# A change to a kernel

A Trainium2 kernel in raw Bass. Each change is traced through the code before it is run; then its result is given, and at the end why.

## The inputs

From the reference program:

~~~python
kernel_name = 'mk_audio_tower_d2_tok_audfeat256_r4_e47ce2'
~~~

The reference program's inputs, by name, type and shape:

~~~text
x: float32 [32, 512, 128]
L0_tok_kernel: float32 [3, 128, 64]
L0_tok_bias: float32 [64]
L0_tok_beta: float32 [64]
L0_tok_moving_mean: float32 [64]
L0_tok_moving_var: float32 [64]
L0_attn_Q: float32 [8, 32, 64]
L0_attn_K: float32 [8, 32, 64]
L0_attn_VO: float32 [8, 64, 64]
L0_ffn_W1: float32 [64, 256]
L0_ffn_b1: float32 [256]
L0_ffn_Wg: float32 [256, 8]
L0_ffn_bg: float32 [8]
L0_ffn_Wd: float32 [8, 256, 64]
L0_ffn_bd: float32 [8, 64]
L1_attn_Wq: float32 [64, 64]
L1_attn_Wk: float32 [64, 64]
L1_attn_Wv: float32 [64, 64]
L1_attn_Wo: float32 [64, 64]
L1_ffn_router_w1: float32 [64, 32]
L1_ffn_router_b1: float32 [32]
L1_ffn_router_w2: float32 [32, 6]
L1_ffn_router_b2: float32 [6]
L1_ffn_expert_w1: float32 [6, 64, 64]
L1_ffn_expert_b1: float32 [6, 64]
L1_ffn_expert_w2: float32 [6, 64, 64]
L1_ffn_expert_b2: float32 [6, 64]
L1_ffn_expert_w3: float32 [6, 64, 64]
L1_ffn_expert_b3: float32 [6, 64]
~~~

## The kernel

This version passes the check below. Parts that the changes do not touch are left out, as marked.

~~~python
import concourse.bass as bass
import concourse.mybir as mybir
from contextlib import ExitStack
F32 = mybir.dt.float32
F16 = mybir.dt.float16
BF16 = mybir.dt.bfloat16
I32 = mybir.dt.int32
ALU = mybir.AluOpType
ACT = mybir.ActivationFunctionType
AX = mybir.AxisListType.X
P = 128
B, T_IN, C_IN = 32, 512, 128
TAPS, D = 3, 64
T = T_IN - TAPS + 1
NB = T_IN // P
H0, R0 = 8, 32
PAIRS = H0 // 2
HID, E0 = 256, 8
HB = HID // P
E1, RH = 6, 32
EP = E1 // 2
SLOTS = H0 * NB
TAIL = T - (NB - 1) * P
XS, WS = 64.0, 256.0
ZS = 1.0 / 128.0
ONE = 512.0
LIN = XS * WS
LOGIT = LIN * ZS * XS
LN_EPS, BN_EPS = 1e-5, 1e-3
TINY = 1e-30
W_HID, W_Z, W_V, W_R, W_E = 0, HID, HID + D, HID + 2 * D, HID + 2 * D + RH
W_ALL = W_E + E1 * D
SEGMENTS = [(W_HID, W_Z), (W_Z, W_V), (W_V, W_R), (W_R, W_E), (W_E, W_ALL)]
SG_HID, SG_Z, SG_V, SG_R, SG_E = range(H0, H0 + 5)
N_SG = H0 + 5
R_D, R_3, R_G, R_L = 0, E0 * D, E0 * D + E1 * D, E0 * D + E1 * D + NB * E0
R_ALL = R_L + NB * E1
LAG = {"front": 0, "attn": 1, "mid": 2, "late": 3}
STEPS = B + max(LAG.values())
TURNS = [
# ... lines 41 to 59 left out
    (22, "mid", "y", 1), (22, "late", "e2", 1),
    (23, "front", "z", 1), (23, "attn", "shift", 7),
    (24, "mid", "y", 2),
    (25, "mid", "y", 3), (25, "late", "e2", 2),
    (26, "late", "o", 0),
    (27, "front", "z", 2), (27, "front", "shift", 0),
    (28, "late", "o", 1),
    (29, "late", "o", 2),
# ... lines 68 to 73 stand in the diff
Y_SLOTS = [slot for slot, _, what, _ in TURNS if what == "y"]
O_SLOTS = [slot for slot, _, what, _ in TURNS if what == "o"]
def begun(b):
# ... lines 77 to 80 left out
    def __init__(self, sem, per, unit=1):
        self.sem, self.per, self.unit = sem, per, unit
# ... lines 83 to 89 left out
class Chain:
    def __init__(self, sem, per):
        self.sem, self.per, self.n = sem, per, 0
    def link(self, eng, b, ins):
        ins.then_inc(self.sem, 1)
        self.n += 1
        eng.wait_ge(self.sem, b * self.per + self.n)
# ... lines 97 to 99 left out
def tower(nc, x, kern, bias, beta, mean, var, Q, K, VO, W1, b1, Wg, bg, Wd, bd, Wq, Wk, Wv, Wo,
          rw1, rb1, rw2, rb2, ew1, eb1, ew2, eb2, ew3, eb3, out):
    ctx = ExitStack()
    with ctx:
        def sb(name, shape, dt=F32):
            return ctx.enter_context(nc.sbuf_tensor(name, shape, dt))
        def ps(name):
            return ctx.enter_context(nc.psum_tensor(name, [P, 512], F32))
        def sem(name):
            return ctx.enter_context(nc.semaphore(name))
        def signal(name, per=1, unit=1):
            return Signal(sem(name), per, unit)
        q_dup = sb("q_dup", [R0, H0, 2, D])
        k_raw = sb("k_raw", [R0, H0, D])
        q_first = sb("q_first", [R0, H0, 2, 1])
        k_first = sb("k_first", [R0, H0, 1])
        wq_dup = sb("wq_dup", [D, 2, D])
        wv_dup = sb("wv_dup", [D, 2, D])
        wk_raw = sb("wk_raw", [D, D])
        wo_raw = sb("wo_raw", [D, D])
        wo_t = sb("wo_t", [D, D])
        w_raw = sb("w_raw", [P, W_ALL])
        w_nrm = sb("w_nrm", [P, W_ALL])
        a_nrm = sb("a_nrm", [P, H0, D])
        w_hi = sb("w_hi", [P, W_ALL], F16)
        w_lo = sb("w_lo", [P, W_ALL], F16)
        a_w = sb("a_w", [P, H0, 2, 2, D], F16)
        z_w = sb("z_w", [P, 2, 2, D], F16)
        amax = sb("amax", [P, N_SG])
        sigma = sb("sigma", [P, N_SG])
        rsigma = sb("rsigma", [P, N_SG])
        exp_scale = sb("exp_scale", [P, H0])
        hid_scale = sb("hid_scale", [P, 1])
        unscale = sb("unscale", [P, N_SG])
        rescale = sb("rescale", [P, N_SG])
        vo_w = sb("vo_w", [P, PAIRS, P])
        wd_w = sb("wd_w", [P, HB, E0 * D])
        wg_w = sb("wg_w", [P, HB, E0])
        b1_c = sb("b1_c", [P, HB])
        rw2_w = sb("rw2_w", [RH, E1])
        rb1_c = sb("rb1_c", [RH, 1])
        e2_w = sb("e2_w", [P, EP, P])
        e3_w = sb("e3_w", [P, EP, P])
        eb1_c = sb("eb1_c", [P, EP])
        eb2_c = sb("eb2_c", [P, EP])
        row = sb("row", [1, R_ALL])
        row_rest = sb("row_rest", [1, 2, R_ALL])
        row_part = sb("row_part", [1, 3, R_ALL], BF16)
        bias_rows = sb("bias_rows", [3, R_ALL], BF16)
        ones_rows = sb("ones_rows", [3, P], BF16)
        k_raw0 = sb("k_raw0", [P, TAPS, D])
        k_sign = sb("k_sign", [P, TAPS, D], BF16)
        bn_raw = sb("bn_raw", [P, 4, D])
        bn_inv = sb("bn_inv", [P, D])
        bn_exp = sb("bn_exp", [P, D])
# ... lines 155 to 160 stand in the diff
        row_no = sb("row_no", [P, NB], I32)
        row_scale = sb("row_scale", [P, NB])
        rank_i = sb("rank_i", [P, E0], I32)
        rank = sb("rank", [P, E0])
        minus_half = sb("minus_half", [P, NB])
        per_one = sb("per_one", [P, NB])
        vo_first = sb("vo_first", [P, PAIRS, D])
# ... lines 168 to 193 left out
        g_max, g_sum, g_inv, g_top = (sb(n, [P, NB]) for n in ("g_max", "g_sum", "g_inv", "g_top"))
        g_off, g_exp, g_key, g_hot, gate = (
# ... lines 196 to 207 left out
        r_off, r_exp, r_p, r_key, r_hot, r_rest, r_is2, r_key2, r_hot2, r_g1, r_g2, r_gate = (
            sb(n, [P, NB, E1]) for n in ("r_off", "r_exp", "r_p", "r_key", "r_hot", "r_rest", "r_is2",
# ... lines 210 to 212 left out
        o_tmp = [sb(f"o_tmp{i}", [P, E1, D]) for i in range(2)]
        out_sb = sb("out_sb", [P, NB, D])
        s_bank = [ps(f"s_bank{i}") for i in range(2)]
        m_bank = [ps(f"m_bank{i}") for i in range(2)]
# ... lines 217 to 231 stand in the diff
        rows_in = sem("rows_in")
        ready = sem("ready")
        x_loaded = signal("x_loaded", 1, 16)
        stored = signal("stored", 2, 16)
        sums_moved = signal("sums_moved", PAIRS, 16)
# ... lines 237 to 270 left out
        gate_exp = signal("gate_exp")
# ... lines 272 to 276 left out
        router_exp = signal("router_exp", 2)
# ... lines 278 to 328 left out
        def active(i, stage):
            return not isinstance(i, int) or 0 <= i - LAG[stage] < B
        def last_use(i, at):
            j, p = i, at
            while True:
                p -= 1
# ... lines 335 to 406 stand in the diff
                    if begun(b - 1):
                        sp.wait_ge(sums_ready.sem, sums_ready.at(b - 1))
                    sp.dma_start(sum_rows[2 * p:2 * p + 2, :], context[0:D + 1:D, p, :]).then_inc(sums_moved.sem, 16)
                if active(i, "front"):
                    b = i
                    if begun(b - 1):
                        sp.wait_ge(signs_ready.sem, signs_ready.at(b - 1))
                    sp.dma_start(x_in[:], x[b].rearrange("(n p) c -> p n c", p=P)).then_inc(x_loaded.sem, 16)
                if active(i, "mid"):
                    move_sums(i - LAG["mid"], PAIRS - 1)
                if active(i, "attn"):
                    for p in range(PAIRS - 1):
                        move_sums(i - LAG["attn"], p)
                if active(i, "late"):
                    b = i - LAG["late"]
                    sp.wait_ge(out_ready.sem, out_ready.at(b, NB - 1))
# ... lines 423 to 435 stand in the diff
                ins.then_inc(pool_setup, 1)
                n += 1
                pool.wait_ge(pool_setup, n)
            for t in (id32, id16, idb):
# ... lines 440 to 453 stand in the diff
                link(g.memset(t[:, :, 0:1], 1.0))
            link(g.memset(ln[0]["parts"][:, :, 0:1], ONE))
            link(g.memset(ln[0]["parts"][:, :, D:D + 1], 0.0))
# ... lines 457 to 465 stand in the diff
                                ALU.pow).then_inc(factor_ready[stage].sem, 1)
            def tree(chain, b, t, n_parts, last_in, last_out, last_sem):
# ... lines 468 to 475 left out
            def body(i, parity):
                for n in range(SLOTS):
                    for _, stage, what, k in turns_of(n):
                        if what == "z" and active(i, stage):
# ... lines 480 to 483 left out
                            g.tensor_tensor(z_t[k][:, 1, :], z_whole[k % 2][:], z_t[k][:, 0, :],
                                            ALU.subtract).then_inc(heads_lo_in.sem, 1)
                    h, t = divmod(n + M_AHEAD, NB)
                    if t == NB - 1:
                        b = i if h >= H0 else i - LAG["attn"]
                        h %= H0
                        if active(i, "attn" if b is not i else "front"):
                            pool.wait_ge(max_ready.sem, max_ready.at(b, NB * h + NB - 1))
                            g.tensor_tensor(shift[:, NB * h:NB * (h + 1)], neg_max[:, NB * h:NB * (h + 1)],
                                            per_one[:], ALU.mult).then_inc(shift_ready.sem, 1)
                    if active(i, "mid"):
# ... lines 495 to 499 left out
                        if n in Y_SLOTS:
                            t = Y_SLOTS.index(n)
                            pool.wait_ge(experts0_in.sem, experts0_in.at(b, t))
                            if t == 0:
# ... lines 504 to 516 stand in the diff
                            pool.wait_ge(experts1_in.sem, experts1_in.at(b, t))
                            if t == 0:
# ... lines 519 to 525 stand in the diff
                if active(i, "late"):
                    po_late.end()
            each_iteration(pool, body)
# ... lines 529 to 535 stand in the diff
                if what == "xq":
                    act.wait_ge(x_turned.sem, x_turned.at(b))
# ... lines 538 to 545 left out
                elif what == "xt2":
                    act.wait_ge(rows2_turned.sem, rows2_turned.at(b))
                    if begun(b - 1):
                        act.wait_ge(hidden_ready.sem, hidden_ready.at(b - 1, HB - 1))
# ... lines 550 to 583 left out
                elif what == "hid" and k == HB - 1:
                    if begun(b - 1):
                        act.wait_ge(experts0_ready.sem, experts0_ready.at(b - 1, NB - 1))
                    for m in range(HB):
                        act.wait_ge(hidden_ready.sem, hidden_ready.at(b, m))
                        a.activation(hid[:, m, :], g_bank[(at - (HB - 1 - m)) % G_BANKS][:], ACT.Gelu,
                                     bias=b1_c[:, m:m + 1], scale=hid_scale[:, 0:1]).then_inc(hidden_in.sem, 1)
                elif what == "rh":
# ... lines 592 to 594 left out
                    a.activation(r_hid[:], G[0:RH, :], ACT.Relu, bias=rb1_c[:, 0:1]).then_inc(router_hidden_in.sem, 1)
                elif what == "e1":
# ... lines 597 to 599 left out
                    a.activation(e1_t[:, k, :], G[:], ACT.Relu, bias=eb1_c[:, k:k + 1]).then_inc(layer1_in.sem, 1)
                elif what == "e2":
# ... lines 602 to 604 left out
                    a.activation(e2_t[:, k, :], G[:], ACT.Relu, bias=eb2_c[:, k:k + 1]).then_inc(layer2_in.sem, 1)
# ... lines 606 to 613 left out
            def store_context(b, p):
                act.wait_ge(contexts_ready.sem, contexts_ready.at(b, NB * p + NB - 1))
                if begun(b - 1):
                    act.wait_ge(attended.sem, attended.at(b - 1, NB - 1))
                if begun(b - 1):
                    act.wait_ge(sums_moved.sem, sums_moved.at(b - 1, p))
                a.activation(context[:, p, :], c_bank[:], ACT.Copy).then_inc(contexts_in.sem, 1)
            def body(i, parity):
                for n in range(SLOTS):
                    mine = turns_of(n)
                    for turn in mine[:1]:
                        if active(i, turn[1]):
                            store_turn(i, parity, *turn)
                    if n >= 1 and active(i, "attn"):
# ... lines 628 to 650 stand in the diff
            n_setup = 0
            def setup(ins):
                nonlocal n_setup
                ins.then_inc(dve_setup, 1)
                n_setup += 1
# ... lines 656 to 723 stand in the diff
                chain.link(dve, b, v.tensor_scalar(w["mu"][:], w["sum"][:], -1.0 / D, None, ALU.mult))
                chain.link(dve, b, v.tensor_tensor(w["d"][:], src[:], over(w["mu"][:, :, None], [P, NB, D]), ALU.add))
            def ln_var(chain, b, which):
                w = ln[which - 1]
                chain.link(dve, b, v.tensor_tensor(w["sq"][:], w["d"][:], w["d"][:], ALU.mult))
                chain.link(dve, b, v.reduce_sum(w["sum2"][:], w["sq"][:], axis=AX))
                v.tensor_scalar(w["var"][:], w["sum2"][:], 1.0 / (D * XS * XS), LN_EPS / (XS * XS),
                                ALU.mult, ALU.add).then_inc(var_ready[which].sem, 1)
            def ln_parts(chain, b, which, dst):
# ... lines 733 to 741 left out
                v.tensor_tensor(w["parts"][:, :, f_lo], dst[:, :, f], w["parts"][:, :, f],
                                ALU.subtract).then_inc(parts_ready[which].sem, 1)
            def ranked(n):
                return over(rank[:, None, 0:n], [P, NB, n])
            def store_turn(i, parity, at, stage, what, k):
                b = i - LAG[stage]
                G = g_bank[at % G_BANKS]
                if what == "zl":
                    dve.wait_ge(late_hi_in.sem, late_hi_in.at(b))
                    v.scalar_tensor_tensor(out=zl_t[:, 1, :], in0=G[:], scalar=ZS, in1=zl_t[:, 0, :],
                                           op0=ALU.mult, op1=ALU.subtract).then_inc(late_lo_in.sem, 1)
                elif what == "conv":
# ... lines 754 to 757 left out
                    v.tensor_tensor(h[:], G[:, 0:NB * D].rearrange("p (n d) -> p n d", n=NB),
                                    over(bn_scale[:, None, :], [P, NB, D]), ALU.mult).then_inc(conv_in.sem, 1)
                    dve.wait_ge(conv_in.sem, conv_in.at(b))
                    ve_front.link(dve, b, v.tensor_tensor(h[:], h[:], over(bn_shift[:, None, :], [P, NB, D]), ALU.add))
                elif what == "vo":
# ... lines 763 to 767 left out
                    v.tensor_tensor(vo_tmp[k % 2][:], G[:].rearrange("p (h d) -> p h d", h=H0),
                                    over(inv, [P, H0, D]), ALU.mult).then_inc(attended_in.sem, 1)
                elif what == "sums":
                    dve.wait_ge(sums_ready.sem, sums_ready.at(b))
                    v.reciprocal(row_inv[:], G[:, 0:SLOTS]).then_inc(sums_inverted.sem, 1)
                    dve.wait_ge(sums_inverted.sem, sums_inverted.at(b))
                elif what == "gate":
# ... lines 775 to 777 left out
                    v.tensor_tensor(g_off[:], logits, over(g_max[:, :, None], [P, NB, E0]),
                                    ALU.subtract).then_inc(gate_offsets.sem, 1)
                elif what == "y":
# ... lines 781 to 786 left out
                    v.tensor_tensor(y_tmp[k % 2][:], G[:].rearrange("p (e d) -> p e d", e=E0),
                                    over(gate[:, k, :, None], [P, E0, D]), ALU.mult).then_inc(experts0_in.sem, 1)
                elif what == "lg":
# ... lines 790 to 794 left out
                    v.scalar_tensor_tensor(out=att_t[:, k, k * P:512], in0=G[:, 0:wide], scalar=0.0,
                                           in1=causal[:, 0:wide], op0=ALU.max, op1=ALU.mult).then_inc(logits_in.sem, 1)
                elif what == "av":
                    dve.wait_ge(late_contexts.sem, late_contexts.at(b))
                    v.tensor_tensor(av_tmp[:], G[:, 0:NB * D].rearrange("p (n d) -> p n d", n=NB),
                                    over(row_scale[:, :, None], [P, NB, D]), ALU.mult).then_inc(late_contexts_in.sem, 1)
# ... lines 801 to 806 left out
                elif what == "rl":
# ... lines 808 to 810 left out
                    v.tensor_tensor(r_off[:], logits, over(r_max[:, :, None], [P, NB, E1]),
                                    ALU.subtract).then_inc(router_offsets.sem, 1)
                elif what == "o":
# ... lines 814 to 819 left out
                    v.tensor_tensor(o_tmp[k % 2][:], G[:, 0:E1 * D].rearrange("p (e d) -> p e d", e=E1),
                                    over(r_gate[:, k, :, None], [P, E1, D]), ALU.mult).then_inc(experts1_in.sem, 1)
            def finish_gate(b):
                def link(ins):
                    ve_mid.link(dve, b, ins)
                dve.wait_ge(gate_exp.sem, gate_exp.at(b))
# ... lines 826 to 830 left out
                v.tensor_tensor(gate[:], g_hot[:], over(g_inv[:, :, None], [P, NB, E0]), ALU.mult).then_inc(gate_ready.sem, 1)
            def route(b):
                def link(ins):
                    ve_late.link(dve, b, ins)
                dve.wait_ge(router_exp.sem, router_exp.at(b, 0))
# ... lines 836 to 842 left out
            def route_second(b):
                def link(ins):
                    ve_late.link(dve, b, ins)
# ... lines 846 to 850 left out
                v.tensor_tensor(r_gap[:], r_second[:], r_inv[:], ALU.subtract).then_inc(gap_ready.sem, 1)
            def finish_route(b):
                def link(ins):
                    ve_late.link(dve, b, ins)
                dve.wait_ge(router_exp.sem, router_exp.at(b, 1))
# ... lines 856 to 861 left out
            def body(i, parity):
                for n in range(SLOTS):
# ... lines 864 to 867 left out
                    m, b = (n + M_AHEAD) % SLOTS, i if n + M_AHEAD >= SLOTS else i - LAG["attn"]
                    if active(i, "front" if b is i else "attn"):
# ... lines 870 to 872 left out
                        v.tensor_reduce(neg_max[:, m:m + 1], m_bank[m % 2][:, 0:T], axis=AX, op=ALU.max,
                                        negate=True).then_inc(max_ready.sem, 1)
                    for turn in mine[2:]:
# ... lines 876 to 925 stand in the diff
                if active(i, "mid"):
# ... lines 927 to 933 stand in the diff
            def product(dst, pairs, start=True):
                for n, (lhs, rhs) in enumerate(pairs):
# ... lines 936 to 951 stand in the diff
                b = i - LAG[stage]
                G, read_out = g_bank[at % G_BANKS], last_use(i, at)
                blk = slice(k * P, (k + 1) * P)
                if what == "xq":
                    pe.wait_ge(signs_ready.sem, signs_ready.at(b))
                    pe.wait_ge(*read_out)
                    for n in range(NB):
                        last = t_.transpose(G[:].bitcast(BF16)[:, n * P:(n + 1) * P], x_sign[:, n, :], idb[:])
# ... lines 960 to 989 left out
                elif what == "sums":
                    pe.wait_ge(sums_moved.sem, sums_moved.at(b, PAIRS - 1))
# ... lines 992 to 996 left out
                elif what == "vo":
                    if k == 0:
                        pe.wait_ge(contexts_in.sem, contexts_in.at(b, PAIRS - 1))
# ... lines 1000 to 1009 left out
                elif what == "gate":
                    pe.wait_ge(hidden_in.sem, hidden_in.at(b, HB - 1))
# ... lines 1012 to 1109 left out
            def body(i, parity):
                for n in range(SLOTS):
# ... lines 1112 to 1123 left out
                    elif active(i, "attn"):
                        scores_max(i - 1, 1 - parity, n + M_AHEAD)
                    for x_ in mine[2:]:
                        if active(i, x_[1]):
                            turn(i, parity, *x_)
                    if n % 2 == 0:
                        p, j = divmod(n // 2 - 2, NB)
                        if p >= 0 and active(i, "attn"):
# ... lines 1132 to 1138 stand in the diff
        'L1_ffn_router_w1', 'L1_ffn_router_b1', 'L1_ffn_router_w2', 'L1_ffn_router_b2',
        'L1_ffn_expert_w1', 'L1_ffn_expert_b1', 'L1_ffn_expert_w2', 'L1_ffn_expert_b2',
        'L1_ffn_expert_w3', 'L1_ffn_expert_b3']
# ... lines 1142 to 1156 left out
~~~

## The check

Each version is built for the chip and then run in the instruction-level simulator with its race detector on. The run must end, and the outputs must be finite and agree with the reference within bounds. A version can fail by a data race, a semaphore race, a deadlock, NaN or inf, wrong values, a read of memory that it has not written, or a refusal by the build. The simulator fills memory that was never written with NaN and refuses most reads of bytes that still belong to an earlier tile.

## Change 1, to the kernel above

~~~diff
--- before.py
+++ after.py
@@ -68,6 +68,14 @@
     (30, "late", "o", 3),
     (31, "front", "z", 3), (31, "front", "shift", 1), (31, "mid", "xt3", 0),
 ]
+STEP_AT = {
+    "signs": 7, "centre1": 13, "var1": 14, "factor1": 14, "parts1": 15,
+    "centre2": 9, "var2": 10, "factor2": 11, "parts2": 12, "gate_exp": 18, "gate": 18,
+    "centre3": 27, "var3": 28, "factor3": 29, "parts3": 30,
+    "centre4": 11, "var4": 12, "factor4": 13, "parts4": 14,
+    "router_exp": 20, "route": 20, "second": 21, "second_exp": 22, "route_end": 23,
+    "store_context": 3,
+}
 G_BANKS = 3
 M_AHEAD = 10
 VO_SLOTS = [slot for slot, _, what, _ in TURNS if what == "vo"]
@@ -155,6 +163,9 @@
         bn_scale = sb("bn_scale", [P, D])
         bn_shift = sb("bn_shift", [P, D])
         id32 = sb("id32", [P, P])
+        ones32 = sb("ones32", [H0, P])
+        top = sb("top", [H0, 1])
+        peak = sb("peak", [H0, H0])
         id16 = sb("id16", [P, P], F16)
         idb = sb("idb", [P, P], BF16)
         causal = sb("causal", [P, 512])
@@ -217,15 +228,20 @@
         c_bank = ps("c_bank")
         g_bank = [ps(f"g_bank{i}") for i in range(G_BANKS)]
         zeroed = sem("zeroed")
+        front_weights_in = sem("front_weights_in")
         weights_in = sem("weights_in")
         consts_made = sem("consts_made")
         pool_setup = sem("pool_setup")
         dve_setup = sem("dve_setup")
         first_off = sem("first_off")
+        heads_folded = sem("heads_folded")
         folded = sem("folded")
         wo_ready = sem("wo_ready")
         amax_ready = sem("amax_ready")
+        amax_turned = sem("amax_turned")
+        peak_ready = sem("peak_ready")
         sigma_ready = sem("sigma_ready")
+        front_ready = sem("front_ready")
         bn_var = sem("bn_var")
         bn_pow = sem("bn_pow")
         rows_split = sem("rows_split")
@@ -335,72 +351,84 @@
                 if p < 0:
                     j, p = j - 1, p + len(TURNS)
                 if isinstance(j, int) and j < 0:
-                    return zeroed, 3
+                    return consts_made, 1
                 _, stage, what, k = TURNS[p]
                 if p % G_BANKS == at % G_BANKS and active(j, stage):
                     read = READ_OUT[what]
                     return read.sem, read.at(j - LAG[stage], k)
         def turns_of(n):
             return [(at, stage, what, k) for at, (slot, stage, what, k) in enumerate(TURNS) if slot == n]
-        def each_iteration(eng, body):
+        def each_iteration(eng, body, after_first=None, after_second=None):
             first = max(LAG.values()) + 1
             for i in range(first):
                 body(i, i % 2)
+                if i == 0 and after_first:
+                    after_first()
+                if i == 1 and after_second:
+                    after_second()
             with eng.Fori(first // 2, B // 2) as two:
                 body(two * 2, 0)
                 body(two * 2 + 1, 1)
             for i in range(B, STEPS):
                 body(i, i % 2)
-        LOADS = 5 + 12 + 3 + HB + 4 + 2 + 2 * NB + 12
+        FRONT_LOADS = 8
+        LOADS = 10 + 2 + HB + 4 + 2 + 2 * NB + 12
         block = ctx.enter_context(nc.Block())
         @block.sync
         def _(sp):
-            n = 0
             def load(dst, src):
                 nonlocal n
-                sp.dma_start(dst, src).then_inc(weights_in, 16)
+                sp.dma_start(dst, src).then_inc(arrived, 16)
                 n += 1
+            n, arrived = 0, front_weights_in
             with nc.allow_non_contiguous_dma(reason="weights, once"):
+                for c in range(2):
+                    load(q_dup[:, :, c, :], Q.rearrange("h r d -> r h d"))
+                load(k_raw[:], K.rearrange("h r d -> r h d"))
                 load(k_raw0[:], kern.rearrange("k c o -> c k o"))
                 for i, v in enumerate((bias, mean, var, beta)):
                     load(bn_raw[:, i, :], v.partition_broadcast(P))
-                for c in range(2):
-                    load(q_dup[:, :, c, :], Q.rearrange("h r d -> r h d"))
-                    load(wq_dup[:, c, :], Wq)
-                    load(wv_dup[:, c, :], Wv)
-                    half = w_raw[D * c:D * c + D, :]
-                    load(half[:, W_HID:W_Z], W1)
-                    load(half[:, W_R:W_E], rw1)
-                    load(half[:, W_E:W_ALL].rearrange("d (e h) -> d e h", e=E1),
-                         ew1.rearrange("e d h -> d e h"))
-                load(k_raw[:], K.rearrange("h r d -> r h d"))
-                load(wk_raw[:], Wk)
-                load(wo_raw[:], Wo)
-                for m in range(HB):
-                    load(wd_w[:, m, :].rearrange("j (e c) -> j e c", e=E0),
-                         Wd[:, m * P:(m + 1) * P, :].rearrange("e j c -> j e c"))
-                load(wg_w[:], Wg.rearrange("(m j) e -> j m e", m=HB))
-                load(b1_c[:], b1.rearrange("(m j) -> j m", m=HB))
-                load(rw2_w[:], rw2)
-                load(rb1_c[:], rb1.rearrange("(r o) -> r o", o=1))
-                load(row[:, R_D:R_3], bd.rearrange("(o e) c -> o (e c)", o=1))
-                load(row[:, R_3:R_G], eb3.rearrange("(o e) c -> o (e c)", o=1))
-                for t in range(NB):
-                    load(row[:, R_G + t * E0:R_G + (t + 1) * E0], bg.rearrange("(o e) -> o e", o=1))
-                    load(row[:, R_L + t * E1:R_L + (t + 1) * E1], rb2.rearrange("(o e) -> o e", o=1))
-                sp.wait_ge(zeroed, 3)
-                for c in range(2):
-                    half = slice(D * c, D * c + D)
-                    load(vo_w[half, :, half], VO.rearrange("(p s) d e -> s d p e", s=2)[c])
-                    load(vo_first[half, :, :], VO.rearrange("(p s) d e -> s d p e", s=2)[c, 0].partition_broadcast(D))
-                    load(e2_w[half, :, half], ew2.rearrange("(p s) d e -> s d p e", s=2)[c])
-                    load(e3_w[half, :, half], ew3.rearrange("(p s) d e -> s d p e", s=2)[c])
-                    load(eb1_c[half, :], eb1.rearrange("(p s) h -> s h p", s=2)[c])
-                    load(eb2_c[half, :], eb2.rearrange("(p s) h -> s h p", s=2)[c])
-            assert n == LOADS, n
-            sp.wait_ge(rows_split, 1)
-            for r in range(3):
-                sp.dma_start(bias_rows[r:r + 1, :], row_part[:, r, :]).then_inc(rows_in, 16)
+            assert n == FRONT_LOADS, n
+            def load_rest():
+                nonlocal n, arrived
+                n, arrived = 0, weights_in
+                with nc.allow_non_contiguous_dma(reason="weights, once"):
+                    load(wo_raw[:], Wo)
+                    load(wk_raw[:], Wk)
+                    for c in range(2):
+                        load(wq_dup[:, c, :], Wq)
+                        load(wv_dup[:, c, :], Wv)
+                        half = w_raw[D * c:D * c + D, :]
+                        load(half[:, W_HID:W_Z], W1)
+                        load(half[:, W_R:W_E], rw1)
+                        load(half[:, W_E:W_ALL].rearrange("d (e h) -> d e h", e=E1),
+                             ew1.rearrange("e d h -> d e h"))
+                    load(row[:, R_D:R_3], bd.rearrange("(o e) c -> o (e c)", o=1))
+                    load(row[:, R_3:R_G], eb3.rearrange("(o e) c -> o (e c)", o=1))
+                    for t in range(NB):
+                        load(row[:, R_G + t * E0:R_G + (t + 1) * E0], bg.rearrange("(o e) -> o e", o=1))
+                        load(row[:, R_L + t * E1:R_L + (t + 1) * E1], rb2.rearrange("(o e) -> o e", o=1))
+                    for m in range(HB):
+                        load(wd_w[:, m, :].rearrange("j (e c) -> j e c", e=E0),
+                             Wd[:, m * P:(m + 1) * P, :].rearrange("e j c -> j e c"))
+                    load(wg_w[:], Wg.rearrange("(m j) e -> j m e", m=HB))
+                    load(b1_c[:], b1.rearrange("(m j) -> j m", m=HB))
+                    load(rw2_w[:], rw2)
+                    load(rb1_c[:], rb1.rearrange("(r o) -> r o", o=1))
+                    sp.wait_ge(zeroed, 3)
+                    for c in range(2):
+                        half = slice(D * c, D * c + D)
+                        load(vo_w[half, :, half], VO.rearrange("(p s) d e -> s d p e", s=2)[c])
+                        load(vo_first[half, :, :], VO.rearrange("(p s) d e -> s d p e", s=2)[c, 0].partition_broadcast(D))
+                        load(e2_w[half, :, half], ew2.rearrange("(p s) d e -> s d p e", s=2)[c])
+                        load(e3_w[half, :, half], ew3.rearrange("(p s) d e -> s d p e", s=2)[c])
+                        load(eb1_c[half, :], eb1.rearrange("(p s) h -> s h p", s=2)[c])
+                        load(eb2_c[half, :], eb2.rearrange("(p s) h -> s h p", s=2)[c])
+                assert n == LOADS, n
+            def move_rows():
+                sp.wait_ge(rows_split, 1)
+                for r in range(3):
+                    sp.dma_start(bias_rows[r:r + 1, :], row_part[:, r, :]).then_inc(rows_in, 16)
             def body(i, parity):
                 def move_sums(b, p):
                     sp.wait_ge(contexts_in.sem, contexts_in.at(b, p))
@@ -423,13 +451,11 @@
                     sp.dma_start(out[b, 0:T - TAIL, :].rearrange("(n p) c -> p n c", p=P),
                                  out_sb[:, 0:NB - 1, :]).then_inc(stored.sem, 16)
                     sp.dma_start(out[b, T - TAIL:T, :], out_sb[0:TAIL, NB - 1, :]).then_inc(stored.sem, 16)
-            each_iteration(sp, body)
+            each_iteration(sp, body, after_first=load_rest, after_second=move_rows)
             sp.wait_ge(stored.sem, stored.at(B - 1, 1))
         @block.gpsimd
         def _(pool):
             g = nc.gpsimd
-            for t in (vo_w, e2_w, e3_w):
-                g.memset(t[:], 0.0).then_inc(zeroed, 1)
             n = 0
             def link(ins):
                 nonlocal n
@@ -440,14 +466,9 @@
                 link(g.memset(t[:], 0.0))
                 link(g.affine_select(out=t[:], in_=t[:], compare_op=ALU.not_equal, fill=1.0, base=0,
                                      pattern=[[-1, P]], channel_multiplier=1))
-            link(g.memset(causal[:], 1.0))
-            link(g.affine_select(out=causal[:], in_=causal[:], compare_op=ALU.is_ge, fill=0.0, base=0,
-                                 pattern=[[1, 512]], channel_multiplier=-1))
-            link(g.iota(row_no[:], pattern=[[P, NB]], base=0, channel_multiplier=1))
-            link(g.iota(rank_i[:], pattern=[[-1, E0]], base=E0, channel_multiplier=0))
             link(g.memset(minus_half[:], -0.5))
             link(g.memset(bn_exp[:], -0.5))
-            link(g.memset(ones_rows[:], 1.0))
+            link(g.memset(ones32[:], 1.0))
             link(g.memset(xq_t[:, T_IN:], 0.0))
             link(g.memset(per_one[:], 1.0 / ONE))
             for t in xn1:
@@ -457,9 +478,14 @@
             g.memset(xq_t[:, 0:T_IN], 0.0).then_inc(consts_made, 1)
             pool.wait_ge(bn_var, 1)
             g.tensor_tensor(bn_inv[:], bn_raw[:, 2, :], bn_exp[:], ALU.pow).then_inc(bn_pow, 1)
-            pool.wait_ge(amax_ready, 1)
-            g.partition_all_reduce(sigma[:], amax[:], P, bass.bass_isa.ReduceOp.max).then_inc(sigma_ready, 1)
-            pool.wait_ge(ready, 1)
+            for t in (vo_w, e2_w, e3_w):
+                g.memset(t[:], 0.0).then_inc(zeroed, 1)
+            link(g.memset(causal[:], 1.0))
+            link(g.affine_select(out=causal[:], in_=causal[:], compare_op=ALU.is_ge, fill=0.0, base=0,
+                                 pattern=[[1, 512]], channel_multiplier=-1))
+            link(g.iota(row_no[:], pattern=[[P, NB]], base=0, channel_multiplier=1))
+            link(g.iota(rank_i[:], pattern=[[-1, E0]], base=E0, channel_multiplier=0))
+            g.memset(ones_rows[:], 1.0).then_inc(consts_made, 1)
             def inverse_root(stage, i, b):
                 pool.wait_ge(var_ready[stage].sem, var_ready[stage].at(b))
                 g.tensor_tensor(ln[stage - 1]["r"][:], ln[stage - 1]["var"][:], minus_half[:],
@@ -504,13 +530,13 @@
                                 if begun(b - 1):
                                     pool.wait_ge(h3_ready.sem, h3_ready.at(b - 1))
                             tree(po_mid, b, y_tmp[t % 2], 8, h1[:, t], h2[:, t], h2_ready.sem)
-                        if n == 11:
+                        if n == STEP_AT["factor2"]:
                             inverse_root(2, i, b)
-                        if n == 29:
+                        if n == STEP_AT["factor3"]:
                             inverse_root(3, i, b)
                     if active(i, "late"):
                         b = i - LAG["late"]
-                        if n == 13:
+                        if n == STEP_AT["factor4"]:
                             inverse_root(4, i, b)
                         if n in O_SLOTS:
                             t = O_SLOTS.index(n)
@@ -519,7 +545,7 @@
                                 if begun(b - 1):
                                     pool.wait_ge(stored.sem, stored.at(b - 1, 1))
                             tree(po_late, b, o_tmp[t % 2], 6, h3[:, t], out_sb[:, t], out_ready.sem)
-                    if active(i, "front") and n == 14:
+                    if active(i, "front") and n == STEP_AT["factor1"]:
                         inverse_root(1, i, i)
                 if active(i, "mid"):
                     po_mid.end()
@@ -529,7 +555,7 @@
         @block.scalar
         def _(act):
             a = nc.scalar
-            act.wait_ge(ready, 1)
+            act.wait_ge(front_ready, 1)
             def store_turn(i, parity, at, stage, what, k):
                 b = i - LAG[stage]
                 G = g_bank[at % G_BANKS]
@@ -628,23 +654,23 @@
                         exp(i - 1, n - 1)
                     if n == 0 and active(i, "mid"):
                         exp(i - 2, SLOTS - 1)
+                    if n % 8 == STEP_AT["store_context"] and n >= 8 and active(i, "attn"):
+                        store_context(i - 1, n // 8 - 1)
+                    if n == STEP_AT["store_context"] and active(i, "mid"):
+                        store_context(i - 2, PAIRS - 1)
                     for turn in mine[1:]:
                         if active(i, turn[1]):
                             store_turn(i, parity, *turn)
-                    if n in (11, 19, 27) and active(i, "attn"):
-                        store_context(i - 1, n // 8 - 1)
-                    if n == 3 and active(i, "mid"):
-                        store_context(i - 2, PAIRS - 1)
-                    if n == 18 and active(i, "mid"):
+                    if n == STEP_AT["gate_exp"] and active(i, "mid"):
                         act.wait_ge(gate_offsets.sem, gate_offsets.at(i - 2))
                         a.activation(g_exp[:], g_off[:], ACT.Exp).then_inc(gate_exp.sem, 1)
-                    if n == 20 and active(i, "late"):
+                    if n == STEP_AT["router_exp"] and active(i, "late"):
                         act.wait_ge(router_offsets.sem, router_offsets.at(i - 3))
                         a.activation(r_exp[:], r_off[:], ACT.Exp).then_inc(router_exp.sem, 1)
-                    if n == 22 and active(i, "late"):
+                    if n == STEP_AT["second_exp"] and active(i, "late"):
                         act.wait_ge(gap_ready.sem, gap_ready.at(i - 3))
                         a.activation(r_e2[:], r_gap[:], ACT.Exp).then_inc(router_exp.sem, 1)
-            each_iteration(act, body)
+            each_iteration(act, body, after_second=lambda: act.wait_ge(ready, 1))
         @block.vector
         def _(dve):
             v = nc.vector
@@ -656,68 +682,83 @@
                 dve.wait_ge(dve_setup, n_setup)
             def over(ap, shape):
                 return ap.broadcast_to(shape)
-            dve.wait_ge(weights_in, 16 * LOADS)
+            def largest(columns):
+                nonlocal n_peaks
+                n_peaks += 1
+                n = columns.stop - columns.start
+                dve.wait_ge(amax_turned, n_peaks)
+                setup(v.reduce_max(top[0:n], c_bank[0:n, 0:P], axis=AX))
+                v.tensor_tensor(peak[0:n, 0:n], id32[0:n, 0:n], over(top[0:n], [n, n]), ALU.mult).then_inc(peak_ready, 1)
+                dve.wait_ge(sigma_ready, n_peaks)
+                setup(v.tensor_scalar(sigma[:, columns], c_bank[:, P:P + n], TINY, None, ALU.max))
+                setup(v.reciprocal(rsigma[:, columns], sigma[:, columns]))
+                setup(v.tensor_scalar(rsigma[:, columns], rsigma[:, columns], WS, None, ALU.mult))
+            n_peaks = 0
+            dve.wait_ge(front_weights_in, 16 * FRONT_LOADS)
             dve.wait_ge(consts_made, 1)
             setup(v.tensor_copy(q_first[:], q_dup[:, :, :, 0:1]))
             setup(v.tensor_copy(k_first[:], k_raw[:, :, 0:1]))
             setup(v.tensor_tensor(q_dup[:], q_dup[:], over(q_first[:], [R0, H0, 2, D]), ALU.subtract))
-            for c in range(2):
-                half = slice(D * c, D * c + D)
-                setup(v.tensor_tensor(vo_w[half, :, half], vo_w[half, :, half], vo_first[half, :, :], ALU.subtract))
             v.tensor_tensor(k_raw[:], k_raw[:], over(k_first[:], [R0, H0, D]), ALU.subtract).then_inc(first_off, 1)
             v.tensor_scalar(bn_raw[:, 2, :], bn_raw[:, 2, :], BN_EPS, None, ALU.add).then_inc(bn_var, 1)
             setup(v.tensor_tensor(bn_raw[:, 0, :], bn_raw[:, 0, :], bn_raw[:, 1, :], ALU.subtract))
             setup(v.tensor_scalar(k_sign[:], k_raw0[:], 0.0, 0.5, ALU.is_ge, ALU.subtract))
+            heads = s_bank[0][:].rearrange("p (h d) -> p h d", h=H0)
+            dve.wait_ge(heads_folded, 1)
+            v.tensor_reduce(amax[:, 0:H0], heads, axis=AX, op=ALU.max,
+                            apply_absolute_value=True).then_inc(amax_ready, 1)
             dve.wait_ge(bn_pow, 1)
             setup(v.tensor_scalar(bn_scale[:], bn_inv[:], 4.0, None, ALU.mult))
             setup(v.tensor_tensor(bn_shift[:], bn_raw[:, 0, :], bn_inv[:], ALU.mult))
             setup(v.tensor_tensor(bn_shift[:], bn_shift[:], bn_raw[:, 3, :], ALU.add))
-            setup(v.tensor_copy(row_part[:, 0, :], row[:]))
-            setup(v.tensor_tensor(row_rest[:, 0, :], row[:], row_part[:, 0, :], ALU.subtract))
-            setup(v.tensor_copy(row_part[:, 1, :], row_rest[:, 0, :]))
-            setup(v.tensor_tensor(row_rest[:, 1, :], row_rest[:, 0, :], row_part[:, 1, :], ALU.subtract))
-            v.tensor_copy(row_part[:, 2, :], row_rest[:, 1, :]).then_inc(rows_split, 1)
-            dve.wait_ge(folded, 1)
-            v.tensor_copy(wo_t[:], g_bank[0][0:D, 0:D]).then_inc(wo_ready, 1)
-            dve.wait_ge(folded, 2)
-            setup(v.tensor_copy(w_raw[:, W_Z:W_R], s_bank[1][:, 0:2 * D]))
-            for s, (lo, hi) in enumerate(SEGMENTS):
-                setup(v.tensor_reduce(amax[:, H0 + s:H0 + s + 1], w_raw[:, lo:hi], axis=AX, op=ALU.max,
-                                      apply_absolute_value=True))
-            heads = s_bank[0][:].rearrange("p (h d) -> p h d", h=H0)
-            v.tensor_reduce(amax[:, 0:H0], heads, axis=AX, op=ALU.max,
-                            apply_absolute_value=True).then_inc(amax_ready, 1)
-            dve.wait_ge(sigma_ready, 1)
-            setup(v.tensor_scalar(sigma[:], sigma[:], TINY, None, ALU.max))
-            setup(v.reciprocal(rsigma[:], sigma[:]))
-            setup(v.tensor_scalar(unscale[:], sigma[:], 1.0 / LIN, None, ALU.mult))
-            setup(v.tensor_scalar(rescale[:], rsigma[:], LIN, None, ALU.mult))
+            largest(slice(0, H0))
             setup(v.tensor_scalar(exp_scale[:], sigma[:, 0:H0], 1.0 / (LOGIT * D ** 0.5), None, ALU.mult))
-            setup(v.tensor_copy(hid_scale[:], unscale[:, SG_HID:SG_HID + 1]))
-            setup(v.tensor_scalar(rsigma[:], rsigma[:], WS, None, ALU.mult))
             setup(v.tensor_tensor(a_nrm[:], heads, over(rsigma[:, 0:H0, None], [P, H0, D]), ALU.mult))
-            for s, (lo, hi) in enumerate(SEGMENTS):
-                setup(v.tensor_scalar(w_nrm[:, lo:hi], w_raw[:, lo:hi], rsigma[:, H0 + s:H0 + s + 1], None, ALU.mult))
-            setup(v.tensor_copy(w_hi[:], w_nrm[:]))
-            setup(v.tensor_tensor(w_lo[:], w_nrm[:], w_hi[:], ALU.subtract))
             for c in range(2):
                 setup(v.tensor_copy(a_w[:, :, 0, c, :], a_nrm[:]))
-                setup(v.tensor_tensor(a_w[:, :, 1, c, :], a_nrm[:], a_w[:, :, 0, c, :], ALU.subtract))
-                setup(v.tensor_copy(z_w[:, 0, c, :], w_hi[:, W_Z:W_V]))
-                setup(v.tensor_copy(z_w[:, 1, c, :], w_lo[:, W_Z:W_V]))
-            setup(v.tensor_scalar(vo_w[:], vo_w[:], 1.0 / XS, None, ALU.mult))
-            setup(v.tensor_scalar(rb1_c[:], rb1_c[:], rescale[0:RH, SG_R:SG_R + 1], None, ALU.mult))
-            setup(v.tensor_scalar(rw2_w[:], rw2_w[:], unscale[0:RH, SG_R:SG_R + 1], None, ALU.mult))
-            setup(v.tensor_scalar(eb1_c[:], eb1_c[:], rescale[:, SG_E:SG_E + 1], None, ALU.mult))
-            setup(v.tensor_scalar(e2_w[:], e2_w[:], unscale[:, SG_E:SG_E + 1], None, ALU.mult))
-            setup(v.tensor_copy(row_scale[:], row_no[:]))
-            setup(v.tensor_scalar(row_scale[:], row_scale[:], 1.0, None, ALU.max))
-            setup(v.reciprocal(row_scale[:], row_scale[:]))
-            setup(v.tensor_scalar(row_scale[:], row_scale[:], sigma[:, SG_Z:SG_Z + 1], 1.0 / LOGIT, ALU.mult, ALU.mult))
-            setup(v.tensor_scalar(row_scale[:], row_scale[:], unscale[:, SG_V:SG_V + 1], None, ALU.mult))
-            setup(v.tensor_copy(rank[:], rank_i[:]))
-            dve.wait_ge(rows_in, 48)
-            v.tensor_copy(g_max[:], row_scale[:]).then_inc(ready, 1)
+                last = v.tensor_tensor(a_w[:, :, 1, c, :], a_nrm[:], a_w[:, :, 0, c, :], ALU.subtract)
+            last.then_inc(front_ready, 1)
+            def setup_rest():
+                dve.wait_ge(weights_in, 16 * LOADS)
+                dve.wait_ge(consts_made, 2)
+                setup(v.tensor_copy(row_part[:, 0, :], row[:]))
+                setup(v.tensor_tensor(row_rest[:, 0, :], row[:], row_part[:, 0, :], ALU.subtract))
+                setup(v.tensor_copy(row_part[:, 1, :], row_rest[:, 0, :]))
+                setup(v.tensor_tensor(row_rest[:, 1, :], row_rest[:, 0, :], row_part[:, 1, :], ALU.subtract))
+                v.tensor_copy(row_part[:, 2, :], row_rest[:, 1, :]).then_inc(rows_split, 1)
+                dve.wait_ge(folded, 1)
+                v.tensor_copy(wo_t[:], c_bank[0:D, 0:D]).then_inc(wo_ready, 1)
+                dve.wait_ge(folded, 2)
+                setup(v.tensor_copy(w_raw[:, W_Z:W_R], c_bank[:, 2 * P:3 * P]))
+                for s, (lo, hi) in enumerate(SEGMENTS):
+                    last = v.tensor_reduce(amax[:, H0 + s:H0 + s + 1], w_raw[:, lo:hi], axis=AX, op=ALU.max,
+                                           apply_absolute_value=True)
+                last.then_inc(amax_ready, 1)
+                for c in range(2):
+                    half = slice(D * c, D * c + D)
+                    setup(v.tensor_tensor(vo_w[half, :, half], vo_w[half, :, half], vo_first[half, :, :], ALU.subtract))
+                setup(v.tensor_scalar(vo_w[:], vo_w[:], 1.0 / XS, None, ALU.mult))
+                largest(slice(H0, N_SG))
+                for s, (lo, hi) in enumerate(SEGMENTS):
+                    setup(v.tensor_scalar(w_nrm[:, lo:hi], w_raw[:, lo:hi], rsigma[:, H0 + s:H0 + s + 1], None, ALU.mult))
+                setup(v.tensor_copy(w_hi[:], w_nrm[:]))
+                setup(v.tensor_tensor(w_lo[:], w_nrm[:], w_hi[:], ALU.subtract))
+                for c in range(2):
+                    v.tensor_copy(z_w[:, 0, c, :], w_hi[:, W_Z:W_V])
+                    v.tensor_copy(z_w[:, 1, c, :], w_lo[:, W_Z:W_V])
+                setup(v.tensor_scalar(unscale[:], sigma[:], 1.0 / LIN, None, ALU.mult))
+                setup(v.tensor_scalar(rescale[:], rsigma[:], LIN / WS, None, ALU.mult))
+                v.tensor_copy(hid_scale[:], unscale[:, SG_HID:SG_HID + 1])
+                v.tensor_scalar(rb1_c[:], rb1_c[:], rescale[0:RH, SG_R:SG_R + 1], None, ALU.mult)
+                v.tensor_scalar(rw2_w[:], rw2_w[:], unscale[0:RH, SG_R:SG_R + 1], None, ALU.mult)
+                v.tensor_scalar(eb1_c[:], eb1_c[:], rescale[:, SG_E:SG_E + 1], None, ALU.mult)
+                v.tensor_scalar(e2_w[:], e2_w[:], unscale[:, SG_E:SG_E + 1], None, ALU.mult)
+                setup(v.tensor_copy(row_scale[:], row_no[:]))
+                setup(v.tensor_scalar(row_scale[:], row_scale[:], 1.0, None, ALU.max))
+                setup(v.reciprocal(row_scale[:], row_scale[:]))
+                setup(v.tensor_scalar(row_scale[:], row_scale[:], sigma[:, SG_Z:SG_Z + 1], 1.0 / LOGIT, ALU.mult, ALU.mult))
+                setup(v.tensor_scalar(row_scale[:], row_scale[:], unscale[:, SG_V:SG_V + 1], None, ALU.mult))
+                v.tensor_copy(rank[:], rank_i[:]).then_inc(ready, 1)
             def ln_centre(chain, b, which, src):
                 w = ln[which - 1]
                 chain.link(dve, b, v.reduce_sum(w["sum"][:], src[:], axis=AX))
@@ -876,50 +917,50 @@
                         if active(i, turn[1]):
                             store_turn(i, parity, *turn)
                     if active(i, "front"):
-                        if n == 7:
+                        if n == STEP_AT["signs"]:
                             dve.wait_ge(x_loaded.sem, x_loaded.at(i))
                             if begun(i - 1):
                                 dve.wait_ge(x_turned.sem, x_turned.at(i - 1))
                             v.tensor_scalar(x_sign[:], x_in[:], 0.0, 0.5, ALU.is_ge, ALU.subtract).then_inc(signs_ready.sem, 1)
-                        if n == 13:
+                        if n == STEP_AT["centre1"]:
                             ln_centre(ve_front, i, 1, h0[parity])
-                        if n == 14:
+                        if n == STEP_AT["var1"]:
                             ln_var(ve_front, i, 1)
-                        if n == 15:
+                        if n == STEP_AT["parts1"]:
                             if begun(i - 2):
                                 dve.wait_ge(contexts_ready.sem, contexts_ready.at(i - 2, SLOTS // 2 - 1))
                             ln_parts(ve_front, i, 1, xn1[parity])
                     if active(i, "mid"):
                         b = i - LAG["mid"]
-                        if n == 9:
+                        if n == STEP_AT["centre2"]:
                             dve.wait_ge(h1_ready.sem, h1_ready.at(b, NB - 1))
                             ln_centre(ve_mid, b, 2, h1)
-                        if n == 10:
+                        if n == STEP_AT["var2"]:
                             ln_var(ve_mid, b, 2)
-                        if n == 12:
+                        if n == STEP_AT["parts2"]:
                             ln_parts(ve_mid, b, 2, xn_other[0])
-                        if n == 18:
+                        if n == STEP_AT["gate"]:
                             finish_gate(b)
-                        if n == 27:
+                        if n == STEP_AT["centre3"]:
                             dve.wait_ge(h2_ready.sem, h2_ready.at(b, NB - 1))
                             ln_centre(ve_mid, b, 3, h2)
-                        if n == 28:
+                        if n == STEP_AT["var3"]:
                             ln_var(ve_mid, b, 3)
-                        if n == 30:
+                        if n == STEP_AT["parts3"]:
                             ln_parts(ve_mid, b, 3, xn_other[1])
                     if active(i, "late"):
                         b = i - LAG["late"]
-                        if n == 11:
+                        if n == STEP_AT["centre4"]:
                             ln_centre(ve_late, b, 4, h3)
-                        if n == 12:
+                        if n == STEP_AT["var4"]:
                             ln_var(ve_late, b, 4)
-                        if n == 14:
+                        if n == STEP_AT["parts4"]:
                             ln_parts(ve_late, b, 4, xn_other[2])
-                        if n == 20:
+                        if n == STEP_AT["route"]:
                             route(b)
-                        if n == 21:
+                        if n == STEP_AT["second"]:
                             route_second(b)
-                        if n == 23:
+                        if n == STEP_AT["route_end"]:
                             finish_route(b)
                 if active(i, "front"):
                     ve_front.end()
@@ -927,7 +968,7 @@
                     ve_mid.end()
                 if active(i, "late"):
                     ve_late.end()
-            each_iteration(dve, body)
+            each_iteration(dve, body, after_first=setup_rest, after_second=lambda: dve.wait_ge(ready, 1))
         @block.tensor
         def _(pe):
             t_ = nc.tensor
@@ -936,16 +977,35 @@
                     last = t_.matmul(dst, lhs, rhs, start=start and n == 0, stop=n == len(pairs) - 1,
                                      skip_group_check=True)
                 return last
-            pe.wait_ge(weights_in, 16 * LOADS)
+            def largest(columns):
+                nonlocal n_peaks
+                n_peaks += 1
+                n = columns.stop - columns.start
+                pe.wait_ge(amax_ready, n_peaks)
+                t_.transpose(c_bank[0:n, 0:P], amax[:, columns], id32[:]).then_inc(amax_turned, 1)
+                pe.wait_ge(peak_ready, n_peaks)
+                product(c_bank[:, P:P + n], [(ones32[0:n, :], peak[0:n, 0:n])]).then_inc(sigma_ready, 1)
+            n_peaks = 0
+            pe.wait_ge(front_weights_in, 16 * FRONT_LOADS)
             pe.wait_ge(consts_made, 1)
-            t_.transpose(g_bank[0][0:D, 0:D], wo_raw[:], id32[0:D, 0:D]).then_inc(folded, 1)
             pe.wait_ge(first_off, 1)
             for h in range(H0):
-                product(s_bank[0][:, h * D:(h + 1) * D], [(q_dup[:, h, :, :].rearrange("r c d -> r (c d)"), k_raw[:, h, :])])
-            product(s_bank[1][:, 0:D], [(wq_dup[:].rearrange("c s d -> c (s d)"), wk_raw[:])])
-            pe.wait_ge(wo_ready, 1)
-            product(s_bank[1][:, D:2 * D], [(wv_dup[:].rearrange("c s d -> c (s d)"), wo_t[:])]).then_inc(folded, 1)
-            pe.wait_ge(ready, 1)
+                last = product(s_bank[0][:, h * D:(h + 1) * D],
+                               [(q_dup[:, h, :, :].rearrange("r c d -> r (c d)"), k_raw[:, h, :])])
+            last.then_inc(heads_folded, 1)
+            largest(slice(0, H0))
+            pe.wait_ge(front_ready, 1)
+            def setup_rest():
+                pe.wait_ge(weights_in, 16 * LOADS)
+                t_.transpose(c_bank[0:D, 0:D], wo_raw[:], id32[0:D, 0:D]).then_inc(folded, 1)
+                pe.wait_ge(wo_ready, 1)
+                product(c_bank[:, 2 * P:2 * P + D], [(wq_dup[:].rearrange("c s d -> c (s d)"), wk_raw[:])])
+                product(c_bank[:, 2 * P + D:3 * P],
+                        [(wv_dup[:].rearrange("c s d -> c (s d)"), wo_t[:])]).then_inc(folded, 1)
+                largest(slice(H0, N_SG))
+            def weights_ready():
+                pe.wait_ge(ready, 1)
+                pe.wait_ge(rows_in, 48)
             def stacked(lo, hi, xt, lhs=True):
                 return [(w[:, lo:hi], xt) if lhs else (xt, w[:, lo:hi]) for w in (w_hi, w_lo)]
             def turn(i, parity, at, stage, what, k):
@@ -1132,7 +1192,7 @@
                             contexts(i - 1, 1 - parity, p, j)
                         if p < 0 and active(i, "mid"):
                             contexts(i - 2, parity, PAIRS - 1, j)
-            each_iteration(pe, body)
+            each_iteration(pe, body, after_first=setup_rest, after_second=weights_ready)
 _INS = ['x', 'L0_tok_kernel', 'L0_tok_bias', 'L0_tok_beta', 'L0_tok_moving_mean', 'L0_tok_moving_var',
         'L0_attn_Q', 'L0_attn_K', 'L0_attn_VO', 'L0_ffn_W1', 'L0_ffn_b1', 'L0_ffn_Wg', 'L0_ffn_bg',
         'L0_ffn_Wd', 'L0_ffn_bd', 'L1_attn_Wq', 'L1_attn_Wk', 'L1_attn_Wv', 'L1_attn_Wo',
~~~

### Trace

1. Hunks in order.
- `STEP_AT`: names the slot numbers.
- New SBUF `ones32` [8,128], `top` [8,1], `peak` [8,8].
- New semaphores `front_weights_in`, `heads_folded`, `amax_turned`, `peak_ready`, `front_ready`.
- `last_use` falls back to `consts_made, 1`; `each_iteration` gains hooks after trips 0 and 1; sync loads split into 8 front loads plus `load_rest` and `move_rows`.
- Pool: `zeroed` memsets, `causal`, iotas and `ones_rows` move later; `partition_all_reduce` and `pool.wait_ge(ready, 1)` removed.
- ACT: waits `front_ready`, then `ready` after trip 1; `store_context` moves ahead of `mine[1:]`.
- DVE: `largest`, front setup, `setup_rest`; several `setup()` wrappers dropped.
- PE: `largest`, `setup_rest` in `c_bank`, `weights_ready`.

2. Constants. `STEP_AT` values match the old literals: 7, 13, 14, 14, 15; 9, 10, 11, 12, 18; 27 to 30; 11 to 14; 20 to 23. `n % 8 == 3 and n >= 8` below SLOTS = 32 gives 11, 19, 27, as before.

3. Load counts. Front: 2 + 1 + 1 + 4 = 8, wait 128. Rest: wo and wk 2, loop 2×5 = 10, rows 2, 2×NB = 8, HB = 2, four singles, 12 halves = 40. `LOADS` = 10+2+2+4+2+8+12 = 40, wait 640. Both asserts hold.

4. Front setup order. Pool raises `consts_made` to 1 after linked memsets of `id32`, `ones32`, `minus_half`, `bn_exp`, `per_one`. DVE raises `first_off` and `bn_var`; Pool gives `bn_pow`. PE writes eight heads into `s_bank[0]` and raises `heads_folded` on the last; the Trainium skill, "TensorE: Matmul & The Clock Gate", states that matmuls complete in program order, so one increment covers all. `q_dup` is written under `setup`, `k_raw` under `first_off`. DVE reduces, `amax_ready` = 1; PE transposes into `c_bank[0:8, 0:128]`, `amax_turned` = 1; DVE writes `top`, `peak`, `peak_ready` = 1; PE writes `c_bank[:, 128:136]`, `sigma_ready` = 1. Does PE write the bank while DVE reads it? `reduce_max` is waited by `setup` before `peak_ready` rises, so no. The chain has no cycle.

5. Operands and values. Transpose of `amax[:, 0:8]` [128,8] gives [8,128] fp32, identity [128,128]. The matmul `ones32[0:n].T @ peak` gives [128,n], column j = top[j], the maximum over partitions on every partition: the same as the removed all-reduce. All operands start at partition 0. `rescale` = (WS/σ)·LIN/WS = LIN/σ, unchanged. `unscale[:]` reads all 13 columns of `sigma`; columns 0:8 and 8:13 are written by the two `largest` calls before it.

6. End of front setup. In the `c` loop, the c = 0 `tensor_tensor` into `a_w[:, :, 1, 0, :]` carries no increment. The next instruction, the c = 1 copy, touches `a_w[:, :, 0, 1, :]`, disjoint, and is waited by `setup`. The last subtraction raises `front_ready`. PE reads `a_w` after `front_ready`. Does that cover the c = 0 write? The Trainium skill, "PSUM — Partial Sum Buffer", calls the VectorE queue strict FIFO, and an increment on a later DVE instruction follows it; a waited instruction also lies between. Heads in `s_bank[0]` are last read under `setup(a_nrm)`, before PE passes `front_ready`.

7. Trip 0 and hooks: deadlock? SP trip 0: only the x load; then `load_rest` needs `zeroed` 3, which Pool gives after `bn_var`, before its loop. DVE `setup_rest` needs `weights_in` 640, `consts_made` 2, raises `rows_split`, then needs `folded` 1 from PE's `setup_rest`, reached once PE ends trip 0. PE trip 0 depends on DVE, ACT and Pool trip 0 work only, since `active` leaves just "front". The look-ahead slots n ≥ 22 use b = i, front. SP trip 1 waits `signs_ready(0)` (DVE trip 0), loads x[1], then `move_sums(0, 0..2)` waits `contexts_in` from ACT trip 1. ACT trip 1 needs PE trip 1, after PE's `setup_rest`, which needs SP's `load_rest` and DVE's `setup_rest`. `move_rows` follows; PE waits `rows_in` 48 only after its trip 1, and SP's three moves complete within trip 1. The fourth context comes in trip 2, after `move_rows`. No cycle shows.

8. `c_bank` in `setup_rest`. PE transposes Wo into [0:64, 0:64]; earlier DVE read `c_bank[:, 128:136]` under `setup`, before `front_ready`. DVE copies, raises `wo_ready`; PE then writes columns 256:384, `folded` = 2. DVE copies them under `setup`, reduces, `amax_ready` = 2. The five reduces write distinct columns; the last increments. PE transposes into [0:5, 0:128], then writes 128:133 after `peak_ready` 2, `sigma_ready` = 2. `top` and `peak` rewrites: PE's first read of `peak` finished before `sigma_ready` 1, which DVE awaited.

9. After `sigma_ready` 2, DVE runs `setup(v.tensor_scalar(sigma[:, columns], c_bank[:, P:P + n], ...))`, a read of `c_bank`. PE waits on nothing further in `setup_rest` and enters trip 1, where `contexts(0, ...)` writes `c_bank` from n = 4 (p = 0, j = 0). Is that write ordered after the read? `pe.wait_ge(ready, 1)` comes only after trip 1. An indirect chain would need a DVE trip 1 increment. DVE trip 1 at n = 0 reduces m = 10 and raises `max_ready`, after its `setup_rest`. Contexts for p = 0 use heads 0 and 1, slots 0 to 7, whose maxima were made in trip 0 (n = 22..31 gives m = 0..9); their shifts likewise. But PE calls `scores_max(i - 1, ..., n + M_AHEAD)` each slot into `m_bank[m % 2]`: m = 12 at n = 2 reuses the bank of m = 10, so it must wait `max_ready` for m = 10, a DVE trip 1 increment. The wait line of `scores_max` is left out; the two-bank rotation requires it in working code. With it, n = 4 follows the read.

10. Removed `pool.wait_ge(ready, 1)`. Pool's loop reads `per_one`, `minus_half`, written and linked by Pool itself; other inputs come with their own signals. `causal`, `row_no`, `rank_i` are linked before `consts_made` 2, which DVE awaits.

11. Unwrapped DVE writes. `z_w`, `hid_scale`, `rb1_c`, `rw2_w`, `eb1_c`, `e2_w` are read by PE or ACT after `ready`; their inputs `w_hi`, `w_lo`, `unscale`, `rescale` are waited by `setup`. `rank` carries `ready`, which DVE awaits after trip 1. Do trip 0 or 1 turns read rest weights? Front "z" turns most plausibly use `a_w`; `z_w`, `vo_w` belong to mid and late, from trip 2. Those lines are left out. `exp_scale` precedes `front_ready`.

12. `last_use` fallback: the `g_bank` tiles are no longer touched in setup, so `consts_made` 1 suffices. The ACT reorder puts `store_context` before `mine[1:]`; its waits are on `contexts_ready` from PE, slot n−1 for (p, j = 3): n//2 − 2 = 3 at n = 10, before slot 11. No later-slot dependence.

13. Weighing. No printed line gives a certain fault. The riskiest new access is the `c_bank` read in the second `largest` against PE's first context write, closed through `max_ready` in the `m_bank` rotation; next come the unwrapped DVE writes, closed by `ready`. A race is the residual risk; the forecast is a pass.

Verdict before the run: it passes the check (chance of passing: 66 in 100).

### Result

The version passed the check.

## Why change 1 passed

A near version failed with a data race:

~~~text
PsumBankConflict: PSUM bank conflict (core 0): DVE READ(c_bank) and the earlier PE WRITE(c_bank) both use PSUM bank 4, partitions 0-31, and nothing orders them: the earlier instruction is PE instruction #58 and engine DVE is only synchronized with PE instructions through #57.
Prior Instruction I-5490 :  PE Matmult out=[dt.float32@c_bank_set+256:[[512, 128], [1, 64]]] in=[dt.float32@wk_raw_set:[[64, 64], [1, 64]], dt.float32@wq_dup_set:[[128, 64], [1, 128]]] start_tensor_calc=True stop_tensor_calc=True tile_size=(64, 128) tile_position=(0, 0) 
[cut]
~~~

From that version to this one:

~~~diff
--- before.py
+++ after.py
@@ -999,6 +999,6 @@
                 pe.wait_ge(weights_in, 16 * LOADS)
                 t_.transpose(c_bank[0:D, 0:D], wo_raw[:], id32[0:D, 0:D]).then_inc(folded, 1)
+                pe.wait_ge(wo_ready, 1)
                 product(c_bank[:, 2 * P:2 * P + D], [(wq_dup[:].rearrange("c s d -> c (s d)"), wk_raw[:])])
-                pe.wait_ge(wo_ready, 1)
                 product(c_bank[:, 2 * P + D:3 * P],
                         [(wv_dup[:].rearrange("c s d -> c (s d)"), wo_t[:])]).then_inc(folded, 1)
~~~

The change moves the setup products for Wo, Wq and Wv out of `g_bank[0]` and `s_bank[1]` into the single bank `c_bank`. PE's transpose of `wo_raw` lands in `c_bank[0:D, 0:D]`. DVE's `v.tensor_copy(wo_t[:], c_bank[0:D, 0:D])` reads it on partitions 0 to 63, and the `wq_dup`/`wk_raw` product writes columns 256:320 on all 128 partitions. The columns are disjoint, but the bank and quadrant are shared. The Trainium skill, "PSUM — Partial Sum Buffer", states the rule: two engines on one bank and quadrant at once collide whatever the addresses. The message applies the same rule.

The line that keeps it right is `pe.wait_ge(wo_ready, 1)`, placed before that product, so PE writes only after the copy completes. In the near version the product stood before the wait. The message names that write (`c_bank_set+256`, 64 columns, `wk_raw_set`, `wq_dup_set`) as PE instruction #58, with DVE synchronized only through #57, the instruction before it, which in the near version's code is the transpose that raises `folded` to 1. The message is cut before it prints the DVE read, but the `wo_t` copy is the only DVE read of `c_bank` between `dve.wait_ge(folded, 1)` and `dve.wait_ge(folded, 2)`. The kernel before the change had the same early order, and it was safe there because the product went to `s_bank[1]` while the copy read `g_bank[0]`.

On a chip. No chip run of this version is shown, and a pass in the simulator leaves that open.

The trace in hindsight. Step 8 decided it: DVE copies, raises `wo_ready`, and only then does PE write columns 256:384. It stated that order without naming the bank-wide collision rule, and step 13 ranked another access as riskiest. Step 9 rested on the left-out wait in `scores_max`. Step 11 guessed which turns read `a_w`, `z_w` and `vo_w`. Step 7's claims about trip 0 and trip 1 dependences also rested on left-out lines. Step 12 named only the `contexts_ready` wait of `store_context`. The printed function also waits on `attended` and `sums_moved` of the batch before, so its "No later-slot dependence" rested in part on slots that are left out. The pass settles, for the checker only, that the second `largest` read of `c_bank` is ordered before the first context write, and that the unwrapped DVE writes are ordered before their readers.

To carry over. When setup products are moved into one shared PSUM bank, check every PE write against every DVE read of that bank and quadrant, disjoint columns included. An order that was safe across two banks needs a semaphore wait once both accesses, by two engines, share one bank and quadrant.
